# A change to a kernel

A Trainium2 kernel in raw Bass. Each change is traced through the code before it is run; then its result is given, and at the end why.

## The inputs

From the reference program:

~~~python
kernel_name = 'mk_gnn_preln_d1_gnn_r8_6732b0'
~~~

The reference program's inputs, by name, type and shape:

~~~text
x: float32 [12500, 256]
src: int32 [212500]
dst: int32 [212500]
edge_attr_128: float32 [212500, 128]
node_vec1: float32 [12500, 1]
node_vec1_n2: float32 [12500, 1]
L0_gnn_z_in: float32 [512, 256]
L0_gnn_z_out: float32 [512, 256]
L0_gnn_W_cent: float32 [1, 256]
L0_gnn_b_cent: float32 [256]
L0_gnn_W_vor: float32 [1, 256]
L0_gnn_b_vor: float32 [256]
L0_gnn_W_sum: float32 [128, 256]
L0_gnn_b_sum: float32 [256]
~~~

## The kernel

This version passes the check below. Parts that the changes do not touch are left out, as marked.

~~~python
from contextlib import ExitStack
import concourse.bass as bass
from concourse import mybir
ALU = mybir.AluOpType
AXIS = mybir.AxisListType
ACT = mybir.ActivationFunctionType
F32 = mybir.dt.float32
BF16 = mybir.dt.bfloat16
F16 = mybir.dt.float16
I32 = mybir.dt.int32
P = 128
TABLES = 0
QUAD = 4
LOAD_TILES = 5
EDGE_SLOTS = 6
NODE_P = 125
WIDE_P = 112
STORE_WINDOWS = 5
X_WINDOWS = 5
HEAD = 100
EPS = 1e-5
SEGMENT_QUADS = (25, 185, 130, 76)
ROW_GROUPS = (2, 2, 2, 2)
SORT_WINDOWS = 100
PIECE_SLOTS = 12
HOT_SLOTS = 9
PIECE_AHEAD = 3
PIECE_LAG = 5
PIECE_END = 6
ROWS_LOADED = 4
GROUPS_LOADED = 8
FOLD_LAG = (4, 6, 6, 2)
BANK_PIECES = (3, 3, 3, 1)
GATHERS = 15
GUEST_GATHERS = 18
GUEST_LEAD = 12
INDEX_RING = 8
INDEX_FIRST = 2
HOT_RING = 5
COUNT_RING = 4
LOAD_AHEAD = 4
ROW_SLOTS = 55
REST_STORE = 6
REST_LOAD = 10
MARK = 2.0 ** 18
COUNT_LAG = 3
TURN_LAG = 4
PRODUCT_LAG = 5
ADD_LAG = 7
Z_LAG = 9
BACK = 28
BACK_LAG = 25
COUNTED = 2
BUDGET = 5.3
BACKLOG = 2.0
BASE = (0.7, 1.2, 2.5)
COST = {"keys": (8.0, 0.0, 0.0), "totals": (0.33, 0.35, 0.0), "starts": (2.0, 0.0, 0.0), "lists": (8.0, 2.0, 0.0),
        "hist": (0.7, 1.0, 0.0), "stats": (0.62, 0.0, 0.0), "degrees": (2.0, 0.0, 0.0), "indegrees": (0.3, 0.0, 0.0),
        "clear": (0.0, 0.0, 2.5), "node": (2.3, 0.0, 1.3), "piece2": (0.75, 0.66, 0.0)}
def gnn_kernel(nc, x, src, dst, edge, cent, vor, z_in, z_out, w_cent, b_cent, w_vor, b_vor, w_sum, b_sum,
               tables, out):
    N, D = x.shape
    E, F = edge.shape
    DEG = z_in.shape[0]
    KZ = DEG // P
    FULL = E // P
    REST = E - FULL * P
    NT = FULL + (REST > 0)
    NQ = -(-NT // QUAD)
    NW = N // NODE_P
    SW = SORT_WINDOWS
    LOC = NODE_P
    ROW, SUM, KEY = F + 2, F + 1, F + 1
    NTP = NQ * QUAD
    NLOAD = FULL // LOAD_TILES
    assert N == NW * NODE_P and NODE_P <= P and NW <= P and F == P and NW == SW
    assert NT % QUAD == 1 and REST > 0 and FULL % LOAD_TILES == 0 and DEG % P == 0
    assert NW % X_WINDOWS == 0 and DEG <= 2048 and sum(SEGMENT_QUADS) == NQ and SW * QUAD <= 512
    NS = len(SEGMENT_QUADS)
    CLEARS = 5
    GUESTS = NW - ROW_SLOTS
    assert GUESTS <= ROW_SLOTS and GUESTS % X_WINDOWS == 0 and ROW_SLOTS % X_WINDOWS == 0 and X_WINDOWS == STORE_WINDOWS
    batches = ((0, GUESTS), (GUESTS, NW))
    REST_PARTS = GUESTS // X_WINDOWS
    X_ORDER = list(range(ROW_SLOTS // X_WINDOWS, NW // X_WINDOWS)) + list(range(REST_PARTS, ROW_SLOTS // X_WINDOWS)) + list(
        range(REST_PARTS))
    order = [i * X_WINDOWS + w for i in X_ORDER for w in range(X_WINDOWS)]
    x_quad = [SEGMENT_QUADS[0] + 4 + 2 * j if i >= REST_PARTS else NQ for j, i in enumerate(X_ORDER)]
    out_quad = [0] * REST_PARTS
    quad0 = [sum(SEGMENT_QUADS[:s]) for s in range(NS + 1)]
    def segment_of(q):
        return max(s for s in range(NS) if quad0[s] <= q)
    edges_in = [(quad0[s + 1] - quad0[s]) * QUAD * P if s + 1 < NS else E - quad0[s] * QUAD * P for s in range(NS)]
    assert max(edges_in) + P < MARK and all(q * QUAD % LOAD_TILES == 0 for q in quad0[:NS])
    rows_in = [P * g for g in ROW_GROUPS]
    GMAX = max(ROW_GROUPS)
    pieces = [edges_in[s] // rows_in[s] + SW for s in range(NS)]
    piece0 = [sum(pieces[:s]) for s in range(NS + 1)]
    CMAX = max(pieces)
    assert CMAX <= 512
    area = [nc.dram_tensor(f"sorted{s}", (edges_in[s] + rows_in[s], ROW), F32).ap() for s in range(NS)]
    def tiles(q):
        return range(min(QUAD, NT - q * QUAD))
    def scattered(slot, n):
        return sum(1 for c in range(min(n, FULL)) if c // LOAD_TILES % EDGE_SLOTS == slot)
    key_chunks = [(0, 0, HEAD), (0, HEAD, NTP // 2), (0, NTP // 2, NT), (1, 0, NTP // 2), (1, NTP // 2, NT)]
    KEYS = len(key_chunks)
    SRC_KEYS = 3
    assert HEAD >= SEGMENT_QUADS[0] * QUAD
    side = [[] for _ in range(NQ)]
    todo = {"totals": [(segment_of(h), ("totals", h, 0)) for h in range(quad0[1], NQ)],
            "piece": [(s, ("piece", s, c)) for s in range(NS - 1) for c in range(pieces[s])],
            "hist": [(0, ("hist", n, 0)) for n in range(NQ)] + [(0, ("indegrees", 0, 0))],
            "node": [x for b, (j0, j1) in enumerate(batches) for x in [(0, ("degrees", b, 0))]
                     + [(0, ("node", j, (j > j0) + 2 * (j < j1))) for j in range(j0, j1 + 1)]],
            "stats": [(0, ("stats", j, 0)) for j in range(NW)]}
    KEYS1 = quad0[1] + KEYS - SRC_KEYS
    STATS0 = quad0[1] + 40
    backlog = [0.0, 0.0, 0.0]
    def cost(item):
        return COST[f"piece{ROW_GROUPS[item[1]]}" if item[0] == "piece" else item[0]]
    def put(q, item):
        side[q].append(item)
        for e in range(3):
            backlog[e] += cost(item)[e]
    put(4, ("lists", 0, 0))
    for i in range(CLEARS):
        put(2 + 4 * i, ("clear", i, 0))
    for i in range(1, SRC_KEYS):
        put(3 * i - 1, ("keys", i, 0))
    for i in range(SRC_KEYS, KEYS):
        put(quad0[1] + i - SRC_KEYS, ("keys", i, 0))
    for s in range(1, NS):
        put(quad0[s] - 4, ("starts", s, 0))
        put(quad0[s] + PIECE_LAG + 1, ("lists", s, 0))
    backlog = [0.0, 0.0, 0.0]
    for q in range(2, NQ):
        s = segment_of(q)
        for e in range(3):
            backlog[e] = max(0.0, backlog[e] + BASE[e] - BUDGET)
        left = [x for x in todo["totals"] if x[0] == s + 1]
        if left and q >= quad0[s] + (6 if s == 0 else 10):
            for _ in range(min(-(-len(left) // max(1, quad0[s + 1] - 4 - q)), len(left))):
                put(q, todo["totals"].pop(0)[1])
        ready = max((o for o in range(NS - 1) if q >= quad0[o + 1] + PIECE_LAG), default=-1)
        left = [x for x in todo["piece"] if x[0] <= ready]
        if left:
            end = quad0[ready + 2] + PIECE_LAG if ready + 2 < NS else NQ + PIECE_END
            for _ in range(min(-(-len(left) // max(1, end - q)), len(left))):
                put(q, todo["piece"].pop(0)[1])
        for _ in range(2):
            j = NW - len(todo["stats"])
            if j < NW and q >= (STATS0 if j < GUESTS else max(x_quad[j // X_WINDOWS], STATS0) + 12):
                put(q, todo["stats"].pop(0)[1])
        for line in ("hist", "node"):
            while q >= KEYS1 and todo[line]:
                kind, b, part = todo[line][0][1]
                if kind == "degrees" and NW - len(todo["stats"]) < (GUESTS, NW)[b]:
                    break
                if max(backlog[e] + min(COST[kind][e], BUDGET) for e in range(3)) > BUDGET + BACKLOG:
                    break
                put(q, todo[line].pop(0)[1])
                if kind == "node" and part % 2 and b % X_WINDOWS == 0 and b <= GUESTS:
                    out_quad[b // X_WINDOWS - 1] = q + REST_STORE
                    x_quad[X_ORDER.index(b // X_WINDOWS - 1)] = q + REST_LOAD
                if kind in ("node", "degrees"):
                    break
    assert not todo["totals"] and not todo["stats"]
    after = [x[1] for kind in ("piece", "hist", "node") for x in todo[kind]]
    side_ahead = [side[q] for q in range(PIECE_AHEAD, NQ)]
    side_ahead = [sum(side[0:PIECE_AHEAD + 1], [])] + side_ahead[1:] + [after] + [[] for _ in range(PIECE_AHEAD - 1)]
    assert len(side_ahead) == NQ
    ahead = pieces[NS - 1] - SW
    tail_adds = sorted([(4 + w * (ahead + 20) // ROW_SLOTS if w < ROW_SLOTS
                         else ahead + BACK_LAG + (w - ROW_SLOTS) * (NW - BACK_LAG - 5) // GUESTS, "z_in", w) for w in range(NW)]
                       + [(ahead + ADD_LAG + w, "product", w) for w in range(NW)]
                       + [(ahead + Z_LAG + w, "z_out", w) for w in range(NW)])
    added = {(kind, w): n + 1 for n, (_, kind, w) in enumerate(tail_adds)}
    guests = [("z_in", w) for _, kind, w in tail_adds if kind == "z_in" and w >= ROW_SLOTS]
    others = [(kind, w) for _, kind, w in tail_adds if kind == "z_out" or kind == "z_in" and w < ROW_SLOTS]
    step_of = {(kind, w): at for at, kind, w in tail_adds}
    lead = {g: step_of[g] - ahead if n < GUEST_GATHERS else GUEST_LEAD for n, g in enumerate(guests)}
    z_order = sorted(guests + others, key=lambda g: (step_of[g] - lead.get(g, 0), g[0] == "z_out"))
    ring_of = {g: (ring, n, order_) for ring, order_ in enumerate((others, guests)) for n, g in enumerate(order_)}
    store_start = list(range(0, SW - STORE_WINDOWS + 1, STORE_WINDOWS)) + [SW - 2, SW]
    with ExitStack() as ctx:
        def sb(name, shape, dt=F32):
            return ctx.enter_context(nc.sbuf_tensor(name, shape, dt))
        def sem(name):
            return ctx.enter_context(nc.semaphore(name))
        base = sb("base", [P, ROW_SLOTS, D])
        acc = sb("acc", [P, SW, SUM])
        assert 6 * NTP <= ROW_SLOTS * D
        work = base[:, :, :].rearrange("p a b -> p (a b)")
        src_i = work[:, 0:NT].bitcast(I32)
        dst_i = work[:, NTP:NTP + NT].bitcast(I32)
        edge_ring = sb("edge_ring", [P, EDGE_SLOTS, LOAD_TILES, ROW])
        z_rows = edge_ring[:, :, :, :].rearrange("p a b f -> p (a b f)")[:, 0:GATHERS * D].rearrange("p (a n) -> p a n", n=D)
        edge_last = sb("edge_last", [P, ROW])
        key_f = sb("key_f", [P, NTP])
        src_w = sb("src_w", [P, NTP], BF16)
        hot_dh = sb("hot_dh", [P, COUNT_RING, 2, LOC, 2], BF16)
        hot_dl = sb("hot_dl", [P, COUNT_RING, 2, NW, 2], BF16)
        dst_parts = sb("dst_parts", [P, 2, NTP], BF16)
        gate_normed = sb("gate_normed", [P, 6 * D])
        gate = gate_normed[:, 0:4 * D].rearrange("p (b n) -> p b n", b=2)
        normed = gate_normed[:, 4 * D:6 * D].rearrange("p (b n) -> p b n", b=2)
        hot_w = sb("hot_w", [P, HOT_RING, 2, SW, 2], BF16)
        hot_t = sb("hot_t", [P, COUNT_RING, 2, SW, 2], BF16)
        z_places = ([z_rows[:, i, :] for i in range(GATHERS)],
                    [area_[:, i * D:(i + 1) * D] for area_ in (dst_parts[:, :, :].rearrange("p k t -> p (k t)").bitcast(F32),
                                                               key_f, gate_normed) for i in range(GUEST_GATHERS // 3)])
        ident = sb("ident", [P, P])
        before_b = sb("before_b", [P, P], BF16)
        after_b = sb("after_b", [P, P], BF16)
        unmark_b = sb("unmark_b", [P, P], BF16)
        ones_b = sb("ones_b", [P, P], BF16)
        ones_f = sb("ones_f", [P, 1])
        mark_col = sb("mark_col", [P, 1])
        zero_col = sb("zero_col", [P, 1])
        pid = sb("pid", [P, 1])
        valid = sb("valid", [P, 2])
        iota_h = sb("iota_h", [P, LOC, 2], BF16)
        iota_c = sb("iota_c", [P, CMAX], F16)
        junk = sb("junk", [P, QUAD, SW], BF16)
        pos_f = sb("pos_f", [P, 4, QUAD])
        pos_i = sb("pos_i", [P, INDEX_RING, QUAD], I32)
        counts = sb("counts", [P, max(SW * QUAD, CMAX)])
        upto = sb("upto", [P, max(SW * QUAD, CMAX)])
        start_of = sb("start_of", [P, 2, SW * QUAD])
        lists = sb("lists", [P, 5, SW])
        n_int = sb("n_int", [P, 2, SW], I32)
        cols = sb("cols", [P, 2])
        row_f = counts[:, 0:CMAX]
        step = upto[:, 0:CMAX]
        row_i = sb("row_i", [P, CMAX], I32)
        wkey = sb("wkey", [P, 2, CMAX])
        piece_ring = sb("piece_ring", [P, PIECE_SLOTS, GMAX, ROW])
        hot_n = sb("hot_n", [P, HOT_SLOTS, GMAX, LOC])
        sumT = hot_t[:, :, :, :, :].rearrange("p b g w t -> p (b g w t)").bitcast(F32)[:, 0:2 * LOC].rearrange("p (b n) -> p b n", b=2)
        vec_cols = sb("vec_cols", [P, 2, NW])
        rows_b = sb("rows_b", [P, 5, D])
        w_sb = sb("w_sb", [P, D])
        stats = sb("stats", [P, 2, 6])
        meanvar = sb("meanvar", [P, NW, 2])
        rstd = sb("rstd", [P, 3, NW])
        shift = sb("shift", [P, NW])
        deg_i = sb("deg_i", [P, NW], I32)
        out_i = sb("out_i", [P, NW], I32)
        fill = piece_ring[:, 0, :, :].rearrange("p k f -> p (k f)")
        iota_n = piece_ring[:, 1, :, :].rearrange("p k f -> p (k f)")[:, 0:P]
        bank = [ctx.enter_context(nc.psum_tensor(f"bank{i}", [P, 512], F32)) for i in range(8)]
        ps_rank = bank[0][:, 0:SW * QUAD]
        ps_total = bank[1]
        ps_piece = [[bank[2], bank[3]] if s == 0 else [bank[2], bank[3], bank[5]] for s in range(NS)]
        iota_ps = bank[4][:, 0:LOC]
        iota_pair = bank[4][:, P:P + LOC].bitcast(BF16).rearrange("p (n t) -> p n t", t=2)
        ps_in_count = bank[5][0:LOC, 0:NW]
        ps_sumT = bank[0:2]
        ps_y = bank[6:8]
        ps_gate = bank[7][0:NODE_P, 0:2 * D]
        s_src_in = sem("s_src_in")
        s_dst_in = sem("s_dst_in")
        s_const_in = sem("s_const_in")
        s_fill_out = sem("s_fill_out")
        s_edge = [sem(f"s_edge{i}") for i in range(EDGE_SLOTS)]
        s_edge_last = sem("s_edge_last")
        s_x = [sem(f"s_x{i}") for i in range(NW // X_WINDOWS)]
        s_scatter = [sem(f"s_scatter{i}") for i in range(EDGE_SLOTS)]
        s_scatter_last = sem("s_scatter_last")
        s_piece_in = [sem(f"s_piece_in{i}") for i in range(PIECE_SLOTS)]
        s_z_row = ([sem(f"s_z_row{i}") for i in range(GATHERS)], [sem(f"s_z_guest{i}") for i in range(GUEST_GATHERS)])
        s_out = [sem(f"s_out{i}") for i in range(REST_PARTS)]
        s_out_late = sem("s_out_late")
        s_guest = [sem(f"s_guest{i}") for i in range(REST_PARTS)]
        s_made = sem("s_made")
        s_cleared = sem("s_cleared")
        s_acc_clear = sem("s_acc_clear")
        s_keys = sem("s_keys")
        s_chain = sem("s_chain")
        s_hot_t = sem("s_hot_t")
        s_snap = sem("s_snap")
        s_sumT = sem("s_sumT")
        s_sumT_sb = sem("s_sumT_sb")
        s_total = sem("s_total")
        s_starts = sem("s_starts")
        s_list_row = sem("s_list_row")
        s_list_col = sem("s_list_col")
        s_step = sem("s_step")
        s_first_row = sem("s_first_row")
        s_first_taken = sem("s_first_taken")
        s_window_of = sem("s_window_of")
        s_lists = sem("s_lists")
        s_hot_w = sem("s_hot_w")
        s_rank = sem("s_rank")
        s_pos = sem("s_pos")
        s_based = sem("s_based")
        s_index = sem("s_index")
        s_row_key = sem("s_row_key")
        s_hot_n = sem("s_hot_n")
        s_piece = sem("s_piece")
        s_summed = sem("s_summed")
        s_hot = sem("s_hot")
        s_count = sem("s_count")
        s_mean = sem("s_mean")
        s_var = sem("s_var")
        s_root = sem("s_root")
        s_deg = sem("s_deg")
        s_in_deg = sem("s_in_deg")
        s_out_deg = sem("s_out_deg")
        s_pre = sem("s_pre")
        s_norm = sem("s_norm")
        s_gate = sem("s_gate")
        s_node = sem("s_node")
        s_y = sem("s_y")
        s_bias = sem("s_bias")
        s_y_bank = sem("s_y_bank")
        s_added = sem("s_added")
        def piece_sums(s, c):
            many = BANK_PIECES[s]
            place = c % many
            return ps_piece[s][c // many % len(ps_piece[s])][0:LOC, place * SUM:(place + 1) * SUM]
        def pieces_of_bank(s, c):
            many = BANK_PIECES[s]
            return min((c // many + 1) * many, pieces[s])
        def by_partition(ap):
            return ap.rearrange("(p w) d -> p w d", w=NW)
        def wait_scattered(eng, n):
            for slot in range(EDGE_SLOTS):
                if scattered(slot, n):
                    eng.wait_ge(s_scatter[slot], 16 * scattered(slot, n))
            if n > FULL:
                eng.wait_ge(s_scatter_last, 16)
        def loaded(engine, ap, top):
            return nc.values_load_multi_w_load_instructions(
                ap, engines=[engine], min_val=0, max_val=top,
                skip_runtime_bounds_check_because="the lists hold numbers that are clamped to this range when they are made")[1]
        class Rows:
            def __init__(self, eng, engine, s):
                self.eng, self.engine, self.s, self.values = eng, engine, s, []
            def load(self, c):
                eng, s = self.eng, self.s
                n = piece0[s] + c
                if c == 0:
                    eng.wait_ge(s_fill_out, 16 * NS)
                    wait_scattered(eng, min(quad0[s + 1] * QUAD, NT))
                    eng.wait_ge(s_lists, s + 1)
                if c % ROWS_LOADED == 0:
                    self.values = loaded(self.engine, row_i[32 * (s % 2):32 * (s % 2) + 1,
                                                            c:min(c + ROWS_LOADED, pieces[s])], edges_in[s])
                if n >= PIECE_SLOTS:
                    eng.wait_ge(s_piece, n - PIECE_SLOTS + 1)
                row = self.values[c % ROWS_LOADED]
                eng.dma_start(piece_ring[:, n % PIECE_SLOTS, 0:ROW_GROUPS[s], :].rearrange("p k f -> p (k f)"),
                              area[s][bass.ds(row, rows_in[s]), :].rearrange("(p k) f -> p (k f)", k=ROW_GROUPS[s])
                              ).then_inc(s_piece_in[n % PIECE_SLOTS], 16)
        block = ctx.enter_context(nc.Block())
        @block.sync
        def _(sp):
            sp.dma_start(src_i[:, 0:FULL], src[0:FULL * P].rearrange("(p t) -> p t", p=P)).then_inc(s_src_in, 16)
            def load_edges(g):
                if g >= EDGE_SLOTS:
                    sp.wait_ge(s_scatter[g % EDGE_SLOTS], 16 * LOAD_TILES * (g // EDGE_SLOTS))
                sp.dma_start(edge_ring[:, g % EDGE_SLOTS, :, 0:F],
                             edge[0:FULL * P, :].rearrange("(p t) f -> p t f", p=P)[
                                 :, g * LOAD_TILES:(g + 1) * LOAD_TILES, :]).then_inc(s_edge[g % EDGE_SLOTS], 16)
            load_edges(0)
            sp.dma_start(dst_i[:, 0:FULL], dst[0:FULL * P].rearrange("(p t) -> p t", p=P)).then_inc(s_dst_in, 16)
            for g in range(1, EDGE_SLOTS):
                load_edges(g)
            sp.wait_ge(s_cleared, 1)
            sp.dma_start(edge_last[0:REST, 0:F], edge[FULL * P:E, :]).then_inc(s_edge_last, 16)
            for s in range(NS):
                sp.dma_start(area[s][edges_in[s]:edges_in[s] + rows_in[s], :].rearrange("(p k) f -> p (k f)", p=P),
                             fill[:, 0:ROW_GROUPS[s] * ROW]).then_inc(s_fill_out, 16)
            for k, v in enumerate((cent, vor)):
                sp.dma_start(vec_cols[0:NODE_P, k, :], v.rearrange("(p w) o -> p (w o)", w=NW)).then_inc(s_const_in, 16)
            for k, v in enumerate((w_cent, w_vor, b_cent, b_vor, b_sum)):
                row = v if k < 2 else v.rearrange("(o d) -> o d", o=1)
                sp.dma_start(rows_b[:, k, :], row[0].partition_broadcast(P)).then_inc(s_const_in, 16)
            sp.dma_start(w_sb[:, :], w_sum).then_inc(s_const_in, 16)
            def x_windows(j):
                i = X_ORDER[j]
                w0, w1 = i * X_WINDOWS, (i + 1) * X_WINDOWS
                at = w0 % ROW_SLOTS
                if i < REST_PARTS:
                    sp.wait_ge(s_guest[i], 32)
                for p0, p1 in ((0, WIDE_P), (WIDE_P, NODE_P)):
                    sp.dma_start(base[p0:p1, at:at + X_WINDOWS, :], by_partition(x)[p0:p1, w0:w1, :]).then_inc(s_x[j], 16)
            def guests_out(i):
                w0 = ROW_SLOTS + i * X_WINDOWS
                sp.wait_ge(s_node, (i + 1) * X_WINDOWS)
                for p0, p1 in ((0, WIDE_P), (WIDE_P, NODE_P)):
                    sp.dma_start(by_partition(out)[p0:p1, w0:w0 + X_WINDOWS, :],
                                 base[p0:p1, i * X_WINDOWS:(i + 1) * X_WINDOWS, :]).then_inc(s_guest[i], 16)
            def guests_in(i):
                w0 = ROW_SLOTS + i * X_WINDOWS
                sp.wait_ge(s_out[i], 32)
                for p0, p1 in ((0, WIDE_P), (WIDE_P, NODE_P)):
                    sp.dma_start(base[p0:p1, i * X_WINDOWS:(i + 1) * X_WINDOWS, :],
                                 by_partition(out)[p0:p1, w0:w0 + X_WINDOWS, :]).then_inc(s_guest[i], 16)
            rows = [Rows(sp, mybir.EngineType.SP, s) for s in range(NS)]
            for q in range(NQ):
                for g in range(EDGE_SLOTS, NLOAD):
                    if -(-(g - EDGE_SLOTS + 1) * LOAD_TILES // QUAD) + LOAD_AHEAD == q:
                        load_edges(g)
                if q == x_quad[0]:
                    sp.wait_ge(s_keys, KEYS)
                for j, at in enumerate(x_quad):
                    if at == q:
# ... lines 411 to 414 left out
                for what, s, i in side_ahead[q]:
                    if what == "piece":
                        rows[s].load(i)
            for c in range(pieces[NS - 1]):
                rows[NS - 1].load(c)
                i, left = divmod(c - ahead - BACK, X_WINDOWS)
                if left == 0 and 0 <= i < REST_PARTS:
# ... lines 422 to 426 left out
        def _(pool):
# ... lines 428 to 436 left out
            for q in range(NQ):
                pool.wait_ge(s_index, q + 1)
                for t in tiles(q):
# ... lines 440 to 442 left out
                    if c < FULL:
# ... lines 444 to 446 left out
                        g.indirect_dma_start(rows, bass.IndirectOffsetOnAxis(index, 0), edge_ring[:, slot, at, :],
                                             None).then_inc(s_scatter[slot], 16)
                    else:
                        pool.wait_ge(s_row_key, NLOAD + 1)
                        g.indirect_dma_start(rows, bass.IndirectOffsetOnAxis(index[0:REST, :], 0),
# ... lines 452 to 467 left out
        def _(dve):
            v = nc.vector
            chained = [0]
            def mark(ins):
                chained[0] += 1
                ins.then_inc(s_chain, 1)
                return chained[0]
            def need(count):
                dve.wait_ge(s_chain, count)
            def link(ins):
                need(mark(ins))
# ... lines 479 to 500 left out
            dve.wait_ge(s_made, 3)
            link(v.tensor_copy(bank[4][:, P:P + LOC], iota_h[:, :, :].rearrange("p n t -> p (n t)").bitcast(F32)))
            link(v.tensor_scalar(valid[:, 0:1], pid[:, :], float(REST), None, ALU.is_lt))
            link(v.tensor_scalar(valid[:, 1:2], valid[:, 0:1], -1.0, None, ALU.add))
# ... lines 505 to 529 left out
            def hot_tiles(to, keys_, h, n):
                part = keys_[:, h * QUAD:(h + 1) * QUAD].rearrange("p (g t) -> p g t", g=2)
                return v.tensor_tensor(to, part.unsqueeze(2).to_broadcast([P, 2, n, 2]),
                                       iota_pair[:, 0:n, :].unsqueeze(1).to_broadcast([P, 2, n, 2]), ALU.is_equal)
            def totals(h):
                if h >= COUNT_RING:
                    dve.wait_ge(s_total, h - COUNT_RING + 1)
                hot_tiles(hot_t[:, h % COUNT_RING, :, :, :], src_w, h, SW).then_inc(s_hot_t, 1)
            def by_window(ap):
                return ap.rearrange("p (g w t) -> p w g t", g=2, t=2)
            def starts(s):
                dve.wait_ge(s_total, quad0[s + 1])
                if s >= 2:
                    dve.wait_ge(s_rank, quad0[s - 1] + 1)
                many = counts[:, 0:SW * QUAD]
                v.tensor_copy(many.rearrange("p (w g t) -> p w g t", g=2, t=2),
                              by_window(ps_total[:, 0:SW * QUAD])).then_inc(s_snap, 1)
                dve.wait_ge(s_snap, s + 1)
                link(v.tensor_tensor_scan(upto[:, 0:SW * QUAD], ones_f[:, 0:1].to_broadcast([P, SW * QUAD]),
                                           many, 0.0, ALU.mult, ALU.add))
                v.tensor_tensor(start_of[:, s % 2, :], upto[:, 0:SW * QUAD], many, ALU.subtract).then_inc(s_starts, 1)
                dve.wait_ge(s_starts, s + 1)
            def make_lists(s):
                b = s % 2
                C = pieces[s]
# ... lines 555 to 574 left out
                if s >= 2:
                    dve.wait_ge(s_summed, piece0[s - 1])
                at = slice(32 * b, 32 * b + 1)
                v.tensor_scalar(row_i[at, 0:C], row_f[at, 0:C], float(edges_in[s]), None, ALU.min).then_inc(s_first_taken, 1)
# ... lines 579 to 582 left out
            def piece(s, c):
                n = piece0[s] + c
                if c == 0:
                    dve.wait_ge(s_lists, s + 1)
                dve.wait_ge(s_piece_in[n % PIECE_SLOTS], 16 * (n // PIECE_SLOTS + 1))
                if n >= HOT_SLOTS:
                    dve.wait_ge(s_piece, n - HOT_SLOTS + 1)
                G = ROW_GROUPS[s]
                v.scalar_tensor_tensor(out=hot_n[:, n % HOT_SLOTS, 0:G, :],
                                       in0=iota_ps.unsqueeze(1).to_broadcast([P, G, LOC]),
                                       scalar=wkey[:, s % 2, c:c + 1],
                                       in1=piece_ring[:, n % PIECE_SLOTS, 0:G, KEY:ROW].to_broadcast([P, G, LOC]),
                                       op0=ALU.add, op1=ALU.is_equal).then_inc(s_hot_n, 1)
                lag = FOLD_LAG[s]
                if c >= lag:
                    fold(s, c - lag)
# ... lines 599 to 602 left out
            def fold(s, c):
                n = piece0[s] + c
                if n == 0:
                    dve.wait_ge(s_acc_clear, CLEARS)
                if c % GROUPS_LOADED == 0:
                    groups[:] = loaded(mybir.EngineType.DVE, row_i[64 + 32 * (s % 2):65 + 32 * (s % 2),
                                                                   c:min(c + GROUPS_LOADED, pieces[s])], SW - 1)
                dve.wait_ge(s_piece, piece0[s] + pieces_of_bank(s, c))
                if n > 0:
                    dve.wait_ge(s_summed, n)
                to = acc[0:LOC, bass.ds(groups[c % GROUPS_LOADED], 1), :].rearrange("p o f -> p (o f)")
                v.tensor_tensor(to, piece_sums(s, c), to, ALU.add).then_inc(s_summed, 1)
            def hist(h):
                b = h % COUNT_RING
                if h >= COUNT_RING:
                    dve.wait_ge(s_count, h - COUNT_RING + 1)
                hot_tiles(hot_dl[:, b, :, :, :], dst_parts[:, 1, :], h, NW)
                hot_tiles(hot_dh[:, b, :, :, :], dst_parts[:, 0, :], h, LOC).then_inc(s_hot, 1)
            def indegrees():
                dve.wait_ge(s_count, NQ)
                v.tensor_scalar(deg_i[0:LOC, :], ps_in_count, DEG - 1.0, None, ALU.min).then_inc(s_in_deg, 1)
            def stat(w):
                if w % X_WINDOWS == 0:
                    dve.wait_ge(s_x[w // X_WINDOWS], 32)
                if w >= 2:
                    dve.wait_ge(s_mean, w - 1)
                link(v.bn_stats(stats[0:NODE_P, w % 2, :], base[0:NODE_P, order[w] % ROW_SLOTS, :]))
                v.bn_aggr(meanvar[0:NODE_P, w, :], stats[0:NODE_P, w % 2, :]).then_inc(s_mean, 1)
                if w + 1 in (GUESTS, NW):
                    w0 = 0 if w < GUESTS else GUESTS
                    dve.wait_ge(s_mean, w + 1)
                    v.tensor_scalar(rstd[0:NODE_P, 0, w0:w + 1], meanvar[0:NODE_P, w0:w + 1, 1], EPS, None,
                                    ALU.add).then_inc(s_var, 1)
            def degrees(b):
                ws = slice(*batches[b])
                dve.wait_ge(s_root, b + 1)
                link(v.reciprocal(rstd[0:NODE_P, 2, ws], rstd[0:NODE_P, 1, ws]))
                v.scalar_tensor_tensor(out=shift[0:NODE_P, ws], in0=meanvar[0:NODE_P, ws, 0], scalar=-1.0,
                                       in1=rstd[0:NODE_P, 2, ws], op0=ALU.mult, op1=ALU.mult).then_inc(s_deg, 1)
                dve.wait_ge(s_const_in, 16 * 8)
            def node_args(w):
                b = w % 2
                if w >= 2:
                    dve.wait_ge(s_node, w - 1)
                for k in range(2):
                    last = v.scalar_tensor_tensor(out=gate[0:NODE_P, b, k * D:(k + 1) * D], in0=rows_b[0:NODE_P, k, :],
                                                  scalar=vec_cols[0:NODE_P, k, order[w]:order[w] + 1], in1=rows_b[0:NODE_P, 2 + k, :],
                                                  op0=ALU.mult, op1=ALU.add)
                    if k == 0:
                        yield
                last.then_inc(s_pre, 1)
                yield
            def node_sum(w):
                b = w % 2
                row = base[0:NODE_P, order[w] % ROW_SLOTS, :]
                dve.wait_ge(s_norm, w + 1)
                m = mark(v.tensor_tensor(row, row, normed[0:NODE_P, b, :], ALU.add))
# ... lines 660 to 667 left out
            def node(w, parts):
                works = ([node_args(w)] if parts >= 2 else []) + ([node_sum(w - 1)] if parts % 2 else [])
                while works:
                    works = [x for x in works if next(x, "done") != "done"]
            def count_out(i):
                w0, w1 = i * COUNTED, (i + 1) * COUNTED
                dve.wait_ge(s_summed, piece0[NS - 1] + ahead + w1)
                v.tensor_scalar(out_i[0:NODE_P, w0:w1], acc[0:NODE_P, w0:w1, F], DEG - 1.0, None,
                                ALU.min).then_inc(s_out_deg, 1)
            def add_to_row(kind, w):
                row = base[0:NODE_P, w % ROW_SLOTS, :]
                if w >= ROW_SLOTS:
                    dve.wait_ge(s_guest[(w - ROW_SLOTS) // X_WINDOWS], 64)
                before = [added[kind_, w] for kind_ in ("z_in", "product", "z_out") if added[kind_, w] < added[kind, w]]
                if before:
                    dve.wait_ge(s_added, max(before))
                if kind == "product":
                    dve.wait_ge(s_y, w + 1)
                    last = v.tensor_tensor(row, ps_y[w % 2][0:NODE_P, 0:D], row, ALU.add)
                else:
                    ring, n, _ = ring_of[kind, w]
                    places = z_places[ring]
# ... lines 690 to 692 left out
            def hot_rows(q):
                if q >= HOT_RING:
                    dve.wait_ge(s_based, q - HOT_RING + 1)
                hot_tiles(hot_w[:, q % HOT_RING, :, :, :], src_w, q, SW).then_inc(s_hot_w, 1)
            def index(q):
                dve.wait_ge(s_pos, q + 1)
                if q >= INDEX_RING:
                    c0 = (q - INDEX_RING) * QUAD
                    for load in sorted({c // LOAD_TILES for c in range(c0, c0 + QUAD)}):
                        dve.wait_ge(s_scatter[load % EDGE_SLOTS], 16 * LOAD_TILES * (load // EDGE_SLOTS + 1))
                v.tensor_copy(pos_i[:, q % INDEX_RING, :], pos_f[:, q % 4, :]).then_inc(s_index, 1)
# ... lines 704 to 709 left out
            for q in range(NQ):
# ... lines 711 to 714 left out
                if q == NQ - 1:
                    index(q - 1)
                    index(q)
                for what, s, i in side[q] + (after if q == NQ - 1 else []):
                    if what == "keys":
                        keys(s)
# ... lines 721 to 740 left out
            dve.wait_ge(s_node, NW)
            for c in range(pieces[NS - 1] + Z_LAG):
                if c < pieces[NS - 1]:
                    piece(NS - 1, c)
                i, late = divmod(c - ahead - COUNT_LAG - COUNTED + 1, COUNTED)
                if late == 0 and 0 <= i < NW // COUNTED:
# ... lines 747 to 751 left out
        def _(act):
# ... lines 753 to 756 left out
            def positions(q):
                act.wait_ge(s_rank, q + 1)
                if q >= 4:
                    act.wait_ge(s_index, q - 3)
                act.wait_ge(s_pos, q)
                part = ps_rank.rearrange("p (g w t) -> p g w t", g=2, t=2)
                for t in range(QUAD):
                    last = a.activation(junk[:, t, :], part[:, t // 2, :, t % 2], ACT.Relu, bias=mark_col[:, :],
                                        accum_out=pos_f[:, q % 4, t:t + 1])
                last.then_inc(s_pos, 1)
            def row_keys(g):
                act.wait_ge(s_keys, 1 if (g + 1) * LOAD_TILES <= HEAD else SRC_KEYS)
                act.wait_ge(s_edge[g % EDGE_SLOTS], 16 * (g // EDGE_SLOTS + 1))
                a.activation(edge_ring[:, g % EDGE_SLOTS, :, KEY], key_f[:, g * LOAD_TILES:(g + 1) * LOAD_TILES],
                             ACT.Copy).then_inc(s_row_key, 1)
            def copy_sum(n):
                act.wait_ge(s_sumT, n + 1)
                if n >= 2:
                    act.wait_ge(s_y, n - 1)
                a.activation(sumT[:, n % 2, :], ps_sumT[n % 2][:, 0:LOC], ACT.Copy).then_inc(s_sumT_sb, 1)
            def store(i):
                w0, w1 = store_start[i:i + 2]
                at = w0 % ROW_SLOTS
                act.wait_ge(s_added, max(added["z_out", w] for w in range(w0, w1)))
                for p0, p1 in ((0, WIDE_P), (WIDE_P, NODE_P)):
                    act.dma_start(by_partition(out)[p0:p1, w0:w1, :], base[p0:p1, at:at + w1 - w0, :]).then_inc(
                        s_out[i] if i < REST_PARTS else s_out_late, 16)
            row_keys(0)
            row_keys(1)
            for q in range(NQ):
                positions(q)
                for g in range(2, NLOAD):
                    if max(0, -(-g * LOAD_TILES // QUAD) - 1) == q:
                        row_keys(g)
                if q == NQ - 2:
                    act.wait_ge(s_edge_last, 16)
                    a.activation(edge_last[:, KEY:ROW], key_f[:, FULL:NT], ACT.Copy).then_inc(s_row_key, 1)
                for what, s, i in side[q] + (after if q == NQ - 1 else []):
                    if what == "degrees":
                        ws = slice(*batches[s])
                        act.wait_ge(s_var, s + 1)
                        a.activation(rstd[0:NODE_P, 1, ws], rstd[0:NODE_P, 0, ws], ACT.Sqrt).then_inc(s_root, 1)
                    elif what == "clear":
                        n = SW // CLEARS
                        a.activation(acc[:, s * n:(s + 1) * n, :].rearrange("p w n -> p (w n)"),
                                     zero_col[:, :].to_broadcast([P, n * SUM]), ACT.Copy).then_inc(s_acc_clear, 1)
                    elif what == "node" and i >= 2:
                        b, w = s % 2, s
                        if s in (0, GUESTS):
                            act.wait_ge(s_deg, 1 if s == 0 else 2)
                        if s >= 2:
                            act.wait_ge(s_node, s - 1)
                        a.activation(normed[0:NODE_P, b, :], base[0:NODE_P, order[w] % ROW_SLOTS, :], ACT.Relu, bias=shift[0:NODE_P, w:w + 1],
                                     scale=rstd[0:NODE_P, 2, w:w + 1]).then_inc(s_norm, 1)
                        act.wait_ge(s_pre, s + 1)
                        if s >= 1:
                            act.wait_ge(s_node, s)
                        a.activation(ps_gate, gate[0:NODE_P, b, :], ACT.Sigmoid).then_inc(s_gate, 1)
            def bias(w):
                act.wait_ge(s_summed, piece0[NS - 1] + ahead + w + 1)
                if w == 0:
                    act.wait_ge(s_y_bank, 1)
                elif w >= 2:
                    act.wait_ge(s_added, added["product", w - 2])
                a.activation(ps_y[w % 2][0:NODE_P, 0:D], rows_b[0:NODE_P, 4, :], ACT.Identity,
                             scale=acc[0:NODE_P, w, F:SUM]).then_inc(s_bias, 1)
            for w in range(NW):
                bias(w)
                copy_sum(w)
                stored = w - (Z_LAG - TURN_LAG + 1)
                if stored in store_start[1:]:
                    store(store_start.index(stored) - 1)
            for i in range(len(store_start) - 1):
                if store_start[i + 1] > NW - 1 - (Z_LAG - TURN_LAG + 1):
                    store(i)
        @block.tensor
        def _(pe):
            t_ = nc.tensor
            def add_totals(h, hot):
                s = segment_of(h)
                if h == quad0[s] and s > 0:
                    pe.wait_ge(s_lists, s)
                    pe.wait_ge(s_snap, s)
                return t_.matmul(ps_total[:, 0:SW * QUAD], ones_b[:, :], hot.rearrange("p g w t -> p (g w t)"),
                                 start=(h == quad0[s]), stop=(h == quad0[s + 1] - 1))
            def totals(h):
                pe.wait_ge(s_hot_t, h + 1)
                add_totals(h, hot_t[:, h % COUNT_RING, :, :, :]).then_inc(s_total, 1)
            def make_lists(s):
                C = pieces[s]
                pe.wait_ge(s_list_row, s + 1)
                pe.wait_ge(s_snap, s + 1)
                t_.matmul(ps_total[0:SW, 0:1], lists[0:1, 2, :], ones_f[0:1, 0:1], start=True, stop=True)
                t_.matmul(ps_total[0:SW, 1:2], lists[0:1, 4, :], ones_f[0:1, 0:1], start=True,
                          stop=True).then_inc(s_list_col, 1)
                pe.wait_ge(s_step, s + 1)
                t_.matmul(ps_total[:, 0:C], cols[0:SW, 1:2].to_broadcast([SW, P]), step[0:SW, 0:C], start=True,
                          stop=True).then_inc(s_first_row, 1)
                pe.wait_ge(s_first_taken, s + 1)
                t_.matmul(ps_total[:, 0:C], ones_f[0:SW, 0:1].to_broadcast([SW, P]), step[0:SW, 0:C], start=True,
                          stop=True).then_inc(s_window_of, 1)
            def rank(q):
                s = segment_of(q)
                if q == quad0[s]:
                    pe.wait_ge(s_starts, s + 1)
                    t_.matmul(ps_rank, ident[:, :], start_of[:, s % 2, :].rearrange("p (w g t) -> p g w t", g=2, t=2),
                              start=True, stop=True)
                pe.wait_ge(s_hot_w, q + 1)
                hot = hot_w[:, q % HOT_RING, :, :, :].rearrange("p g w t -> p (g w t)")
                t_.matmul(ps_rank, before_b[:, :], hot, start=False, stop=True,
                          skip_group_check=True).then_inc(s_rank, 1)
            def rebase(q):
                pe.wait_ge(s_pos, q + 1)
                hot = hot_w[:, q % HOT_RING, :, :, :].rearrange("p g w t -> p (g w t)")
                t_.matmul(ps_rank, after_b[:, :], hot, start=False, stop=False, skip_group_check=True)
                t_.matmul(ps_rank, unmark_b[:, :], hot, start=False, stop=True, skip_group_check=True).then_inc(s_based, 1)
            def piece(s, c):
                n = piece0[s] + c
                many, banks = BANK_PIECES[s], len(ps_piece[s])
                pe.wait_ge(s_hot_n, n + 1)
                if c % many == 0:
                    if c >= many * banks:
                        pe.wait_ge(s_summed, n - many * (banks - 1))
                    elif s > 0:
                        pe.wait_ge(s_summed, piece0[s])
                    if s == 1 and c == 0:
                        pe.wait_ge(s_in_deg, 1)
                to = piece_sums(s, c)
                for k in range(ROW_GROUPS[s]):
                    last = t_.matmul(to, hot_n[:, n % HOT_SLOTS, k, :], piece_ring[:, n % PIECE_SLOTS, k, 0:SUM], start=(k == 0),
                                     stop=(k == ROW_GROUPS[s] - 1))
                last.then_inc(s_piece, 1)
            def turn(w):
                pe.wait_ge(s_summed, piece0[NS - 1] + ahead + w + 1)
                if w >= 2:
                    pe.wait_ge(s_sumT_sb, w - 1)
                t_.matmul(ps_sumT[w % 2][:, 0:LOC], acc[0:NODE_P, w, 0:F], ident[0:NODE_P, 0:LOC],
                          start=True, stop=True).then_inc(s_sumT, 1)
            def product(n):
                if n == 0:
                    pe.wait_ge(s_in_deg, 1)
                    pe.wait_ge(s_node, NW)
                pe.wait_ge(s_sumT_sb, n + 1)
                pe.wait_ge(s_bias, n + 1)
                t_.matmul(ps_y[n % 2][0:NODE_P, 0:D], sumT[:, n % 2, :], w_sb[:, :], start=False, stop=True,
                          skip_group_check=True).then_inc(s_y, 1)
            def count(h):
                b = h % COUNT_RING
                pe.wait_ge(s_hot, h + 1)
                for t in tiles(h):
                    last = t_.matmul(ps_in_count, hot_dh[:, b, t // 2, :, t % 2], hot_dl[:, b, t // 2, :, t % 2],
                                     start=(h == 0 and t == 0), stop=(h == NQ - 1 and t == len(tiles(h)) - 1))
                last.then_inc(s_count, 1)
            for h in range(quad0[1]):
                totals(h)
            for q in range(NQ):
                rank(q)
                for what, s, i in side[q] + (after if q == NQ - 1 else []):
                    if what == "totals":
                        totals(s)
                    elif what == "lists":
                        make_lists(s)
                    elif what == "hist":
                        count(s)
                    elif what == "piece":
                        piece(s, i)
                rebase(q)
            pe.wait_ge(s_in_deg, 1)
            pe.wait_ge(s_node, NW)
            for b in range(2):
                last = t_.matmul(ps_y[b][0:NODE_P, 0:D], ident[:, 0:NODE_P], rows_b[:, 4, :], start=True, stop=True)
            last.then_inc(s_y_bank, 1)
            for c in range(pieces[NS - 1] + PRODUCT_LAG):
                if c < pieces[NS - 1]:
                    piece(NS - 1, c)
                if c >= ahead + PRODUCT_LAG:
                    product(c - ahead - PRODUCT_LAG)
                if ahead + TURN_LAG <= c < pieces[NS - 1] + TURN_LAG:
                    turn(c - ahead - TURN_LAG)
_INS = ['x', 'src', 'dst', 'edge_attr_128', 'node_vec1', 'node_vec1_n2', 'L0_gnn_z_in', 'L0_gnn_z_out',
        'L0_gnn_W_cent', 'L0_gnn_b_cent', 'L0_gnn_W_vor', 'L0_gnn_b_vor', 'L0_gnn_W_sum', 'L0_gnn_b_sum']
def kernel(**inputs):
    import numpy as _np
    import concourse.bacc as _bacc
    from concourse import mybir as _mybir
    from concourse.bass_utils import run_bass_kernel_spmd as _run
    nc = _bacc.Bacc("TRN2", target_bir_lowering=False, num_devices=1)
    arrays, aps = {}, {}
    for name in _INS:
        a = _np.ascontiguousarray(inputs[name])
        arrays[f"in_{name}_dram"] = a
        aps[name] = nc.dram_tensor(f"in_{name}_dram", a.shape, _mybir.dt.from_np(a.dtype), kind="ExternalInput").ap()
    n, d = inputs['x'].shape
    f = inputs['edge_attr_128'].shape[1]
    out = nc.dram_tensor("out_0_dram", (n, d), _mybir.dt.float32, kind="ExternalOutput").ap()
    tables = [nc.dram_tensor(f"table{t}", (n // NODE_P * P, f), _mybir.dt.float32).ap() for t in range(TABLES)]
    gnn_kernel(nc, aps['x'], aps['src'], aps['dst'], aps['edge_attr_128'], aps['node_vec1_n2'], aps['node_vec1'],
               aps['L0_gnn_z_in'], aps['L0_gnn_z_out'], aps['L0_gnn_W_cent'], aps['L0_gnn_b_cent'],
               aps['L0_gnn_W_vor'], aps['L0_gnn_b_vor'], aps['L0_gnn_W_sum'], aps['L0_gnn_b_sum'], tables, out)
    r = _run(nc, [arrays], core_ids=[0])
    return r.results[0]["out_0_dram"]
~~~

## The check

Each version is built for the chip and then run in the instruction-level simulator with its race detector on. The run must end, and the outputs must be finite and agree with the reference within bounds. A version can fail by a data race, a semaphore race, a deadlock, NaN or inf, wrong values, a read of memory that it has not written, or a refusal by the build. The simulator fills memory that was never written with NaN and refuses most reads of bytes that still belong to an earlier tile.

## Change 1, to the kernel above

~~~diff
--- before.py
+++ after.py
@@ -22,14 +22,14 @@
 SEGMENT_QUADS = (25, 185, 130, 76)
 ROW_GROUPS = (2, 2, 2, 2)
 SORT_WINDOWS = 100
-PIECE_SLOTS = 12
-HOT_SLOTS = 9
+PIECE_SLOTS = 14
+HOT_SLOTS = 12
 PIECE_AHEAD = 3
 PIECE_LAG = 5
 PIECE_END = 6
 ROWS_LOADED = 4
 GROUPS_LOADED = 8
-FOLD_LAG = (4, 6, 6, 2)
+FOLD_LAG = (6, 9, 9, 2)
 BANK_PIECES = (3, 3, 3, 1)
 GATHERS = 15
 GUEST_GATHERS = 18
@@ -39,7 +39,7 @@
 HOT_RING = 5
 COUNT_RING = 4
 LOAD_AHEAD = 4
-ROW_SLOTS = 55
+ROW_SLOTS = 50
 REST_STORE = 6
 REST_LOAD = 10
 MARK = 2.0 ** 18
@@ -252,7 +252,7 @@
         bank = [ctx.enter_context(nc.psum_tensor(f"bank{i}", [P, 512], F32)) for i in range(8)]
         ps_rank = bank[0][:, 0:SW * QUAD]
         ps_total = bank[1]
-        ps_piece = [[bank[2], bank[3]] if s == 0 else [bank[2], bank[3], bank[5]] for s in range(NS)]
+        ps_piece = [[bank[2], bank[3]] + ([bank[5]] if s > 0 else []) + ([bank[6]] if s < NS - 1 else []) for s in range(NS)]
         iota_ps = bank[4][:, 0:LOC]
         iota_pair = bank[4][:, P:P + LOC].bitcast(BF16).rearrange("p (n t) -> p n t", t=2)
         ps_in_count = bank[5][0:LOC, 0:NW]
~~~

### Trace

1. Diff, in order.
   - `PIECE_SLOTS` 12→14: `piece_ring`, `s_piece_in`, SP load waits.
   - `HOT_SLOTS` 9→12: `hot_n` and its wait on `s_piece`.
   - `FOLD_LAG` (4,6,6,2)→(6,9,9,2): the DVE distance between `piece` and `fold`.
   - `ROW_SLOTS` 55→50: `base`, `GUESTS`, `REST_PARTS`, `X_ORDER`, `s_out`, `s_guest`, tail order.
   - `ps_piece`: bank 6 joins segments 0, 1 and 2. The lists become [2,3,6], [2,3,5,6], [2,3,5,6], [2,3,5].

2. Space. `piece_ring` grows 2·2·130·4 = 2080 B and `hot_n` 3·2·125·4 = 3000 B. `base` shrinks by 20·D bytes. The asserted 6·1664 = 9984 ≤ 50·D needs D ≥ 200, and `ps_gate` in one bank bounds D at 256. Net growth is between −40 and +1080 B. Semaphores: two more for `s_piece_in`, one each for `s_out` and `s_guest`.

3. Rings. Does the longer fold lag starve PE? Segment 0: `piece(0,9)` waits for `s_summed` ≥ n−6 = 3. Before hot tile 9, DVE has run `fold` up to 8−6 = 2, which makes 3. Segment 1: c=12 needs three folds past the segment's start; DVE has reached 11−9 = 2, again three. c=15 needs six and gets folds 0..5. `fold(3)` in segment 0 comes after `piece(0,9)` and needs `s_piece` 6. Hot reuse at n=12 waits for `s_piece` ≥ 1. No cycle there.

4. Row slots. GUESTS = 50, REST_PARTS = 10, `X_ORDER` = 10..19 then 0..9, so windows 50..99 use slots 0..49 first. The reload waits for `s_guest[i]` ≥ 32 after `guests_out(i)`. `store_start` is 0,5,..,95,98,100; `at` = 45 and 48 for the last two, with no wrap. `guests_in(9)` comes at ahead+73, inside the 100 steps left. DVE needs guest group i at ahead+25+7i; its store needs the add of product 5i+9 at ahead+16+5i, which is earlier. The guest gather ring: gather n≥18 has key about 13+1.4n past ahead, while guest n−18 is added at about −0.2+1.4n. That closes too.

5. Bank 6. Who else writes it? `ps_y = bank[6:8]`, so `ps_y[0]` is bank 6. After its quad loop PE runs `pe.wait_ge(s_in_deg, 1)`, `pe.wait_ge(s_node, NW)`, then `t_.matmul(ps_y[b][0:NODE_P, 0:D], ident..., start=True...)`. Neither wait names `s_summed`.

6. Which pieces sit in bank 6 at that moment? `pieces[2]` = 130·4·128/256 + 100 = 360. Pieces 357, 358, 359 form group 119, and 119 % 4 = 3 selects bank 6, columns 0..386. At c=357 PE waits for `s_summed` ≥ n−9, i.e. all folds through 347. That frees the previous group in the bank; nothing on PE before the two identity matmuls waits for folds 357..359. `fold(2,357)` cannot even start before `s_piece` covers 359, because `pieces_of_bank` returns 360. The wait for `piece0[3]` sits in `piece(3,0)`, after the two identity matmuls.

7. Could `s_node` = 100 imply those folds? Only if a node came after them on DVE. Batch 0 stats start at q=65, two per quad, finishing near 89. Nodes then go at up to one per quad: with roughly three hists, a total and a segment 0 piece, DVE spends about 3.2 of 4.6 spare units, giving one node in under two quads. Batch 0 ends around 140–180, its reload and stats take about 22 quads, and batch 1 then needs some 50–70 quads. That is near q=260. Segment 2 pieces only start at q = 340+5 = 345 and end in `after`. `s_in_deg` also falls early, as about three hists per quad finish the 416. Thus both PE waits are met long before piece 359.

8. Does engine order help? PE matmuls run in program order among themselves, so piece 359 lands, then the identity matmul follows into partitions 0..124, columns 0..D−1 of bank 6. The DVE add `v.tensor_tensor(to, piece_sums(s, c), to, ALU.add)` reads the same bank and partitions. The Trainium skill's PSUM page requires semaphore guarding by bank × quadrant; here PE write and DVE read have no order, and bytes overlap as well. With banks 2, 3 and 5 alone, bank 6 held no piece sums, so those two waits were enough; the new member removes that separation.

9. Left-out lines: the end of DVE `piece`, which presumably drains the lagging folds, is not printed. It cannot add a wait to PE, whose block is printed whole.

10. Weighing: the rings, row slots and space close. The bank 6 overlap is present on the schedule as computed and precedes any value comparison; overwritten sums would follow if PE wins. The forecast is a data race report on bank 6 between PE's identity matmul and the last segment 2 folds.

Verdict before the run: it fails with a data race (chance of passing: 4 in 100).

### Result

The version failed with a data race.

~~~text
PsumBankConflict: PSUM bank conflict (core 0): DVE READ(bank6) and the earlier PE WRITE(bank6) both use PSUM bank 6, partitions 0-31, and nothing orders them: the earlier instruction is PE instruction #5306 and engine DVE is only synchronized with PE instructions through #5303.
Prior Instruction I-55511 :  PE Matmult wait:S[s_node]>=100 out=[dt.float32@bank6_set:[[512, 125], [1, 256]]] in=[dt.float32@rows_b_set+1024:[[1280, 128], [1, 256]], dt.float32@ident_set:[[128, 128], [1, 125]]] start_tensor_calc=True stop_tensor_calc=True tile_size=(128, 128) tile_position=(0, 0) 
Current Instruction I-37519 : DVE TensorTensor out=[dt.float32@acc_set:R[DVE_tmp_37524][[12900, 125], [1, 129]]] in=[dt.float32@bank6_set:[[512, 125], [1, 129]], dt.float32@acc_set:R[DVE_tmp_37524][[12900, 125], [1, 129]]] op=AluOpType.add  update:S[s_summed]++1
~~~

## Trying a fix

Steps 5 and 6 found this fault: #5306, waiting on `s_node>=100` with D=256, is the identity matmul into bank 6; DVE's unordered read is a segment 2 fold. The repair must place all earlier segments' folds before `ps_y[0]` is written.

~~~diff
--- before.py
+++ after.py
@@ -924,4 +924,5 @@
             pe.wait_ge(s_in_deg, 1)
             pe.wait_ge(s_node, NW)
+            pe.wait_ge(s_summed, piece0[NS - 1])
             for b in range(2):
                 last = t_.matmul(ps_y[b][0:NODE_P, 0:D], ident[:, 0:NODE_P], rows_b[:, 4, :], start=True, stop=True)
~~~

`s_summed` at `piece0[NS - 1]` counts every fold of segments 0 to 2, and segment 3 leaves bank 6 out, so no fold read can meet `ps_y[0]`. Deadlock looks unlikely: `piece(NS - 1, 0)` already waits for the same count before its first matmul, so the wait only moves ahead of two matmuls. The remaining risk is in the tail: reloads and guest gathers with 50 row slots, which the first fault may have hidden. Chance of passing: 88 in 100.

The patched version passed the check.

The run confirms that the added wait on `s_summed` closes the conflict and that no second fault shows in the tail; the patched version was not run on a chip. The patch cures the fault and keeps the whole change. It gives up only the overlap of the two identity matmuls with the last segment 2 folds. The printed code shows no other place to mend.

## Why change 1 failed

The deciding rule is in the message and in the Trainium skill's PSUM page: accesses of two engines to one bank and quadrant need a semaphore between them. A chip would be harmed when the two meet: a collision error with wrong reads, or sums overwritten before the fold. In the passing kernel bank 6 held no piece sums, which protected these lines.

The trace in hindsight. The forecast was right. Step 6 decided it, with steps 5 and 8 supplying the unguarded matmul. Step 7's quad numbers for the nodes are an estimate; the message confirms only that the `s_node` wait gave no order after the folds. Step 9 guesses that unprinted lines of `piece` drain the lagging folds; the finding does not rest on it. The patched version keeps the larger rings and 50 row slots and passes, which settles steps 2 to 4 for the simulator.

To carry over. When a PSUM bank joins a rotation, find every other name that covers the bank and check, in each quadrant that both use, that the use that comes later is ordered, by its own wait or through others, after the last access of the earlier one. Here that is the identity matmul after the last fold that reads bank 6. The waits that sufficed before may not give that order.
